# Adaptive layer-norm transformer block with attention and a top-2 expert layer

A Trainium2 kernel in raw Bass, and a series of changes to it. Each change is traced through the code, then its result is given.

The kernel runs NB batches through a software pipeline in which each engine has its own instruction stream and a loop over steps, which the tensor, scalar and vector engines close with `last` and `tail` and Pool with `tail`. The tensor engine makes projections, attention scores, expert products and transposes in eight PSUM banks that are reused throughout. ScalarE takes the exponentials and some copies, the vector engine takes biases, statistics, expert selection and accumulation, and Pool takes most of the first normalisation, the gating and the residual adds after it. Semaphores alone order the engines: each producer adds to a named counter, and most consumers wait for a count derived from the batch and chunk index. SP loads most inputs, restacks most rows for the score matmuls and stores each batch once its residual count has arrived.

## The inputs

The reference program's inputs, by name, type and shape:

~~~text
L0_attn_x: float32 [16, 256, 128]
L0_attn_Wqkv: float32 [128, 384]
L0_attn_bqkv: float32 [384]
L0_attn_r_sigma: float32 []
L0_attn_Wproj: float32 [128, 128]
L0_attn_bproj: float32 [128]
L0_ffn_w_router: float32 [8, 128]
L0_ffn_b_router: float32 [8]
L0_ffn_w_experts: float32 [8, 128, 128]
L0_ffn_b_experts: float32 [8, 128]
L0_c: float32 [16, 128]
L0_wmod: float32 [128, 768]
~~~

## The kernel

This version passes the check below. Parts that the changes do not touch are left out, as marked.

~~~python
from contextlib import ExitStack
import concourse.bass as bass
from concourse import mybir
F32 = mybir.dt.float32
F32R = mybir.dt.float32r
U32 = mybir.dt.uint32
ALU = mybir.AluOpType
ACT = mybir.ActivationFunctionType
AX = mybir.AxisListType
LN_EPS = 1e-5
GATE_MIN = 0.25
def adaln_block(nc, x, w_qkv, b_qkv, sigma, w_proj, b_proj, w_router, b_router, w_experts, b_experts, cond, w_mod, out):
    NB, T, C = x.shape
    P = 128
    NT = T // P
    NE = w_router.shape[0]
    HD = 8
    H = C // HD
    R = 4
    G = H // R
    ROWS = P // R
    VH = 40
    NC = 4
    EC = NE // NC
    STEPS = NE * NT
    NQKV = 3 * C
    NN = 2 * R * 2 * G
    xv = x.rearrange("b (p t) c -> b p (t c)", t=NT)
    ov = out.rearrange("b (p t) c -> b p (t c)", t=NT)
    rb_dram = nc.dram_tensor("rb_rows", [NB, 3 * C], F32).ap()
    with ExitStack() as ctx:
        def sb(name, shape, dt=F32):
            return ctx.enter_context(nc.sbuf_tensor(name, shape, dt))
        def sem(name):
            return ctx.enter_context(nc.semaphore(name))
        scores = ctx.enter_context(nc.psum_tensor("scores", [P, R, NT * T], F32))
        att_ps = ctx.enter_context(nc.psum_tensor("att_ps", [P, 512], F32))
        ffn_ps = ctx.enter_context(nc.psum_tensor("ffn_ps", [P, 512], F32))
        mid_ps = ctx.enter_context(nc.psum_tensor("mid_ps", [P, 512], F32))
        qkv_ps = ctx.enter_context(nc.psum_tensor("qkv_ps", [P, 512], F32))
# ... lines 41 to 214 left out
        def has(b):
            return 0 <= b < NB
        def f_bank(b, c):
            if b <= NB - 4:
                return (qkv_ps, ffn_ps, att_ps if b < NB - 4 else qkv_ps, ffn_ps)[c][:, :]
            if b == NB - 3:
                return (qkv_ps, ffn_ps)[c % 2][:, :]
            if b == NB - 2:
                return (qkv_ps[:, :], scores[:, 0, :], scores[:, 1, :], scores[:, 3, :])[c]
            return (ffn_ps[:, :], att_ps[:, :], qkv_ps[:, :], scores[:, 1, :])[c]
        def x_bank(b):
            return qkv_ps[:, 0:T] if b < 2 else mid_ps[:, T:2 * T]
        def v_bank(b):
            return qkv_ps if b > 0 else ffn_ps
        def p_bank(b):
            return mid_ps if b < NB - 1 else scores[:, 2, :]
# ... lines 231 to 234 left out
        def stacked(b):
            return 16 * (7 * (b // 2 + 1) - (2 if b % 2 == 0 else 0))
        def steps(b, n):
            return STEPS * b + n - (STEPS // 2 if b == NB - 1 else 0)
        hl_f = hl[:, :, :].bitcast(F32)
        st_f = st[:, :, :, :].bitcast(F32)
        np_f = norm_parts[:, :].bitcast(F32)
        block = ctx.enter_context(nc.Block())
        @block.sync
        def _(sp):
            sp.dma_start(c_sb[:, :], cond).then_inc(ld_c, 16)
            sp.dma_start(w_mod_sb[:, 0:2 * C], w_mod[:, 0:2 * C]).then_inc(ld_mod, 16)
            sp.dma_start(x_all[:, 1, :], xv[1]).then_inc(ld_x0, 16)
            sp.dma_start(bq_all[:, :], b_qkv.partition_broadcast(P)).then_inc(ld_bq, 16)
            sp.dma_start(w_mod_sb[:, 2 * C:6 * C], w_mod[:, 2 * C:6 * C]).then_inc(ld_gate, 16)
            sp.dma_start(sig[:, 0:1], sigma.partition_broadcast(1)).then_inc(ld_sig, 16)
            sp.dma_start(we_sb[:, :, :], w_experts.rearrange("e o d -> o e d")).then_inc(ld_we, 16)
            sp.dma_start(wr_sb[:, :], w_router).then_inc(ld_wr, 16)
            sp.dma_start(bp16[:, :], b_proj.partition_broadcast(NB)).then_inc(ld_bp, 16)
            sp.dma_start(wproj_sb[:, :], w_proj).then_inc(ld_proj, 16)
            sp.dma_start(br_all[:, :], b_router.partition_broadcast(P)).then_inc(ld_br, 16)
            sp.dma_start(be_sb[0:NE, :], b_experts).then_inc(ld_be, 16)
            sp.dma_start(be_sb[NE:2 * NE, :], b_experts).then_inc(ld_be, 16)
            def stack(b):
                par = b % 2
                done = st_in[par]
                if b < 2:
                    sp.wait_ge(st_ok[b], 2)
                sp.wait_ge(hi_ok, b + 1)
                sp.dma_start(st_f[0:P:4, par, :, :], hl_f[:, 0:4:2, :]).then_inc(done, 16)
                sp.wait_ge(lo_ok, b + 1)
# ... lines 266 to 276 left out
            def step(k):
                if has(k + 1):
                    stack(k + 1)
                if k == -1:
                    sp.dma_start(x_all[:, 2:4, :], xv[2:4].rearrange("b p n -> p b n")).then_inc(ld_x1, 16)
                    sp.wait_ge(gates_ok, 2)
                    sp.dma_start(rb_dram, rb16[:, :]).then_inc(st_rb, 16)
                    sp.wait_ge(st_rb, 16)
                    sp.dma_start(rb_all[:, 0, :], rb_dram[0].partition_broadcast(P)).then_inc(ld_rb[0], 16)
                if has(k) and has(k + 1):
                    sp.dma_start(rb_all[:, k + 1, :], rb_dram[k + 1].partition_broadcast(P)).then_inc(ld_rb[(k + 1) % 2], 16)
                if k >= 0 and has(k + 4):
                    sp.dma_start(x_all[:, k + 4, :], xv[k + 4]).then_inc(ld_xb[k % 2], 16)
                if has(k - 3):
                    if k - 3 == NB - 1:
                        sp.wait_ge(last_ok, 1)
                    else:
                        sp.wait_ge(res_ok, k - 2)
                    sp.dma_start(ov[k - 3], x_all[:, k - 3, :]).then_inc(stored, 16)
            for k in range(-1, NB + 3):
                step(k)
            sp.wait_ge(stored, 16 * NB)
        @block.gpsimd
        def _(pool):
            nc.gpsimd.memset(ident[:, :], 0.0).then_inc(ident_z, 1)
            pool.wait_ge(ident_z, 1)
            nc.gpsimd.affine_select(out=ident[:, :], in_=ident[:, :], compare_op=ALU.not_equal, fill=1.0, base=0,
                                    pattern=[[-1, P]], channel_multiplier=1).then_inc(ident_ok, 1)
            nc.gpsimd.memset(expo[:, :], -0.5).then_inc(expo_ok, 1)
            nc.gpsimd.memset(eps[:, :], LN_EPS * C).then_inc(expo_ok, 1)
            nc.gpsimd.iota(slot_e[:, :, :, :], [[0, NT], [0, 2], [1, NE]], base=0, channel_multiplier=0,
                           allow_small_or_imprecise_dtypes=True).then_inc(slot_ok, 1)
            pool.wait_ge(expo_ok, 2)
            pool.wait_ge(cols_ok, 1)
            def preset(par, half):
                nc.gpsimd.tensor_copy(st[:, par, :, half * T:(half + 1) * T],
                                      ones_col[:, half:half + 1].unsqueeze(1).broadcast_to([P, G, T])).then_inc(st_ok[par], 1)
            def rsqrt(n, b, par, bn, ve_ok, rstd_ok):
                pool.wait_ge(bn, b + 1)
                nc.gpsimd.tensor_tensor(ve[:, n, :], stats[:, n, par, 2:6:3], eps[:, :], ALU.add).then_inc(ve_ok, 1)
                pool.wait_ge(ve_ok, b + 1)
                nc.gpsimd.tensor_tensor(rstd[:, n, :], ve[:, n, :], expo[:, :], ALU.pow).then_inc(rstd_ok, 1)
            def normalise(b, par):
                pool.wait_ge(rstd1, b + 1)
                for t in range(NT):
                    i = nc.gpsimd.tensor_scalar(xn[:, par, t * C:(t + 1) * C], x_all[:, b, t * C:(t + 1) * C],
                                                stats[:, 0, par, 3 * t + 1:3 * t + 2], rstd[:, 0, t:t + 1], ALU.subtract, ALU.mult)
                i.then_inc(xn_ok, 1)
            def gate(b):
                par = b % 2
                pool.wait_ge(acc_step, STEPS * (b + 1))
                nc.gpsimd.tensor_tensor(gated[:, par, :].rearrange("p (t c) -> p t c", t=NT), acc[:, par, :, :],
                                        rb_all[:, b, 2 * C:3 * C].unsqueeze(1).broadcast_to([P, NT, C]), ALU.mult).then_inc(gated_ok, 1)
                pool.wait_ge(gated_ok, b + 1)
                nc.gpsimd.tensor_tensor(x_all[:, b, :], x_all[:, b, :], gated[:, par, :], ALU.add).then_inc(res_ok, 1)
            def weigh(k):
                par = k % 2
                pool.wait_ge(ld_rb[par], 16 * (k // 2 + 1))
                if k == 0:
                    pool.wait_ge(ld_proj, 16)
                else:
                    pool.wait_ge(proj_ps, k)
                nc.gpsimd.tensor_tensor(wg[:, :], wproj_sb[:, :], rb_all[:, k, 0:C], ALU.mult).then_inc(wg_ok, 1)
                xs = x_all[:, k, :].rearrange("p (t c) -> p t c", t=NT)
                nc.gpsimd.tensor_tensor(xs, xs, rb_all[:, k, C:2 * C].unsqueeze(1).broadcast_to([P, NT, C]), ALU.add).then_inc(xp_ok, 1)
            def step(k):
                par = k % 2
                if k < 0:
                    rsqrt(0, k + 2, par, bn1, ve1, rstd1)
                    if k == -1:
                        normalise(k + 2, par)
                        pool.wait_ge(norm_ok, 1)
                        preset(1, 0)
                        preset(1, 1)
                        nc.gpsimd.memset(vpad[:, 1, :, :, :].rearrange("p t h w -> p (t h w)"), 0.0).then_inc(vpad1_ok, 1)
                if has(k + 1) and k >= 0:
                    pool.wait_ge(qkf_ok, k + 2)
                    nc.gpsimd.tensor_tensor(sq[:, :, :], qkf[:, :, :], qkf[:, :, :], ALU.mult).then_inc(sq_ok, 1)
                    pool.wait_ge(hi_ok, k + 2)
                    nc.gpsimd.tensor_tensor(hl[:, 1:4:2, :], qkf[:, :, :], hl_f[:, 0:4:2, :], ALU.subtract).then_inc(lo_ok, 1)
                if has(k - 1):
                    rsqrt(1, k - 1, (k + 1) % 2, bn2, ve2, rstd2)
                if has(k + 2) and k >= 0:
                    rsqrt(0, k + 2, par, bn1, ve1, rstd1)
                    normalise(k + 2, par)
                if has(k - 3):
                    gate(k - 3)
                if has(k):
                    weigh(k)
            def tail():
                b = NB - 1
                rsqrt(1, b, b % 2, bn2, ve2, rstd2)
                pool.wait_ge(x2n_ok, NB)
                gate(b - 2)
                pool.wait_ge(h2_hi_ok, NB)
                nc.gpsimd.tensor_tensor(h2_lo[:, b % 2, :], h2[:, :], h2_hi[:, b % 2, :].bitcast(F32), ALU.subtract).then_inc(h2_parts, 1)
                q = (b - 1) % 2
                wide = gated[:, q, :].rearrange("p (t c) -> p t c", t=NT)
                for e in range(1, NE // 2):
                    pool.wait_ge(prod_ok, e + 1)
                    if e > 1:
                        pool.wait_ge(sum_ok, e - 1)
                    nc.gpsimd.tensor_tensor(wide, wide if e > 1 else prod[:, 0, :, :], prod[:, e, :, :], ALU.add).then_inc(sum_ok, 1)
                pool.wait_ge(acc_step, steps(b, 0))
                pool.wait_ge(sum_ok, NE // 2 - 1)
                nc.gpsimd.tensor_tensor(wide, wide, acc[:, q, :, :], ALU.add).then_inc(sum_ok, 1)
                pool.wait_ge(sum_ok, NE // 2)
                nc.gpsimd.tensor_tensor(wide, wide, rb_all[:, b - 1, 2 * C:3 * C].unsqueeze(1).broadcast_to([P, NT, C]), ALU.mult).then_inc(gated_ok, 1)
                pool.wait_ge(gated_ok, b)
                nc.gpsimd.tensor_tensor(x_all[:, b - 1, :], x_all[:, b - 1, :], gated[:, q, :], ALU.add).then_inc(res_ok, 1)
            preset(0, 0)
            for k in range(-2, NB):
# ... lines 389 to 391 left out
        def _(act):
            two_sigma = nc.alloc_register(mybir.EngineType.Activation, "two_sigma")
            nc.scalar.dma_start(x_all[:, 0, :], xv[0]).then_inc(ld_x, 16)
            nc.scalar.dma_start(wqkv_sb[:, :], w_qkv).then_inc(ld_qkv, 16)
            nc.scalar.preload_act_table(ACT.Exp)
            act.wait_ge(ct_ps, 1)
            nc.scalar.activation(silu_t[:, 0, :], ffn_ps[:, 0:NB], ACT.Exp, scale=-1.0).then_inc(c_exp, 1)
            def preset():
                act.wait_ge(cols_ok, 1)
                nc.scalar.copy(st[:, 0, :, T:2 * T], ones_col[:, 1:2].unsqueeze(1).broadcast_to([P, G, T])).then_inc(st_ok[0], 1)
            def weights():
                act.wait_ge(ld_qkv, 16)
                for a in range(2):
                    i = nc.scalar.copy(wqk_sb[:, a, :].rearrange("p (r d g) -> p r d g", r=R, d=HD),
                                       wqkv_sb[:, a * C:(a + 1) * C].rearrange("p (r g d) -> p r d g", r=R, g=G))
                i.then_inc(wqk_ok, 1)
            def high_parts():
                act.wait_ge(qkf_ok, 1)
                nc.scalar.copy(hl[:, 0:4:2, :], qkf[:, :, :]).then_inc(hi_ok, 1)
            def norm_high(b):
                act.wait_ge(n_ps, b + 1)
                nc.scalar.copy(norm_hi[norm_tile(b)], qkv_ps[norm_tile(b)]).then_inc(nh_ok, 1)
            def first_low_rows():
                act.wait_ge(lo_ok, 1)
                act.wait_ge(st_ok[0], 2)
                nc.scalar.dma_start(st_f[2:P:4, 0, :, :], hl_f[:, 1:3, :]).then_inc(st_in[0], 16)
            def first_norm_rows():
                act.wait_ge(norm_ok, 1)
                nc.scalar.dma_start(st_f[3:P:16, 0, :, 0:T], np_f[0:NN // 2, :]).then_inc(st_in[0], 16)
            def exp(k, g, half):
# ... lines 422 to 432 left out
            def heads_out(b):
                act.wait_ge(pv_done, G * (b + 1))
                nc.scalar.copy(o_sb[:, :], att_ps[:, 0:T]).then_inc(o_ok, 1)
# ... lines 436 to 441 left out
            def mask_rows(b):
                act.wait_ge(m_ps, b + 1)
                nc.scalar.copy(mask_t[:, :], mid_ps[0:2 * NE, 0:T]).then_inc(m_sb, 1)
# ... lines 445 to 490 left out
                start_acc(b - 2)
                exp(b, 2, 1)
                second_norm(b - 1)
                exp(b, 3, 0)
                exp(b, 3, 1)
            def products(b, c):
                p = EC * (c % (NC // 2)) + NE // 2 * (b - NB + 2)
                act.wait_ge(f_ps, NC * b + c + 1)
                for e in range(EC):
                    for t in range(NT):
                        i = nc.scalar.mul(prod[:, p + e, t, :], f_bank(b, c)[:, (t * EC + e) * C:(t * EC + e + 1) * C],
                                          mask[:, b % 2, t, 0, EC * c + e:EC * c + e + 1].bitcast(F32))
                    i.then_inc(prod_ok, 1)
            def tail():
                b = NB - 1
                mask_rows(b - 1)
                heads_out(b)
                start_acc(b - 1)
                products(b - 1, 0)
                second_norm(b)
                act.wait_ge(h2_ok, NB)
                nc.scalar.copy(h2_hi[:, b % 2, :], h2[:, :]).then_inc(h2_hi_ok, 1)
                products(b - 1, 1)
                mask_rows(b)
                products(b, 2)
                products(b, 3)
            preset()
            weights()
            for k in range(-2, NB - 1):
                step(k)
            last()
            tail()
        @block.vector
        def _(dve):
            v = nc.vector
            def columns():
                v.tensor_reduce(ones_col[:, 0:1], ident[:, 11:P:16], AX.X, ALU.add)
                v.tensor_reduce(ones_col[:, 1:2], ident[:, 3:P:16], AX.X, ALU.add).then_inc(cols_ok, 1)
            def silu():
                dve.wait_ge(c_exp, 1)
                v.tensor_scalar(silu_t[:, 0, :], silu_t[:, 0, :], 1.0, None, ALU.add).then_inc(c_den, 1)
                dve.wait_ge(c_den, 1)
                v.reciprocal(silu_t[:, 1, :], silu_t[:, 0, :]).then_inc(c_rec, 1)
                dve.wait_ge(c_rec, 1)
                v.tensor_tensor(s_t[:, :], ffn_ps[:, 0:NB], silu_t[:, 1, :], ALU.mult).then_inc(c_silu, 1)
            def modulation(n):
                dve.wait_ge((mod_ps, mod2_ps)[n], 1)
# ... lines 538 to 583 left out
            def expert_weights(half):
                if half == 0:
                    dve.wait_ge(wet_ps, 1)
                    v.tensor_copy(wr_t[:, :], att_ps[:, 2 * C:2 * C + NE]).then_inc(wr_sb_ok, 1)
                    v.tensor_copy(we_t[:, 0:512], ffn_ps[:, :])
                else:
                    v.tensor_copy(we_t[:, 512:2 * 512], mid_ps[:, :]).then_inc(wet_sb, 1)
                    dve.wait_ge(be_hi_ok, 1)
                    dve.wait_ge(nw_ok, 3)
                    v.scalar_tensor_tensor(be_parts[:, :], be_hi[:, :].bitcast(F32), be_col[0:2 * NE, :], be_sb[:, :], ALU.mult, ALU.add).then_inc(be_ok, 1)
            def ln_stats(n, b, par, done):
                v.bn_stats(stats[:, n, par, :], x_all[:, b, :].rearrange("p (t c) -> p c t", t=NT)).then_inc(done, 1)
            def experts(b, c):
                q = b % 2
                bank = f_bank(b, c)
                dve.wait_ge(f_ps, NC * b + c + 1)
                for e in range(EC):
                    for t in range(NT):
                        j = NT * (EC * (c if b != NB - 2 else c - NC // 2) + e) + t
                        y = bank[:, (t * EC + e) * C:(t * EC + e + 1) * C]
                        m = mask[:, q, t, 0, EC * c + e:EC * c + e + 1].bitcast(F32)
                        if j < NT and b == NB - 1:
                            dve.wait_ge(gated_ok, b - 1)
                            dve.wait_ge(mask_ok, b + 1)
                            v.tensor_scalar(acc[:, q, t, :], y, m, None, ALU.mult).then_inc(acc_step, 1)
                            continue
                        if j < NT:
                            dve.wait_ge(acc_init, b + 1)
                        else:
                            dve.wait_ge(acc_step, steps(b, j - NT + 1))
                        v.scalar_tensor_tensor(acc[:, q, t, :], y, m, acc[:, q, t, :], ALU.mult, ALU.add).then_inc(acc_step, 1)
            def queries_keys(b):
                dve.wait_ge(qk_ps, b + 1)
                if b == 0:
                    dve.wait_ge(bqk_ok, 1)
                v.tensor_tensor(qkf[:, :, :], qkv_ps[:, :].rearrange("p (a n) -> p a n", a=2),
                                bqk_col[:, :].unsqueeze(2).broadcast_to([P, 2, T]), ALU.add).then_inc(qkf_ok, 1)
            def high_parts(b):
                dve.wait_ge(st_in[(b - 1) % 2], stacked(b - 1))
                v.tensor_tensor(hl[:, 0:4:2, :], qkv_ps[:, :].rearrange("p (a n) -> p a n", a=2),
                                bqk_col[:, :].unsqueeze(2).broadcast_to([P, 2, T]), ALU.add).then_inc(hi_ok, 1)
            def norm_rows(b):
                dve.wait_ge(n_ps, b + 1)
                if b == 0:
                    v.tensor_copy(norm_hi[norm_tile(b)], qkv_ps[norm_tile(b)]).then_inc(nh_ok, 1)
                dve.wait_ge(nh_ok, b + 1)
                if b == 0:
                    dve.wait_ge(nw_ok, 3)
                tile = norm_tile(b)
                v.scalar_tensor_tensor(norm_parts[tile], norm_hi[tile].bitcast(F32), lo_col[tile[0], :], qkv_ps[tile],
                                       ALU.mult, ALU.add).then_inc(norm_ok, 1)
            def values(b):
                dve.wait_ge(v_ps, b + 1)
                if b == 1:
                    dve.wait_ge(vpad1_ok, 1)
                v.tensor_tensor(vpad[:, b % 2, :, :, 0:HD],
                                v_bank(b)[:, 0:NT * C].rearrange("p (t h d) -> p t h d", t=NT, d=HD),
                                bq_all[:, 2 * C:3 * C].rearrange("p (h d) -> p h d", d=HD).unsqueeze(1).broadcast_to([P, NT, H, HD]),
                                ALU.add).then_inc(v_ok, 1)
            def first_residual(b):
                dve.wait_ge(proj_ps, b + 1)
                dve.wait_ge(xp_ok, b + 1)
                v.tensor_tensor(x_all[:, b, :], p_bank(b)[:, 0:NT * C], x_all[:, b, :], ALU.add).then_inc(x1_ok, 1)
            def second_stats(b):
                dve.wait_ge(x1_ok, b + 1)
                ln_stats(1, b, b % 2, bn2)
            def normalise(b):
                par = b % 2
                dve.wait_ge(rstd2, b + 1)
                for t in range(NT):
                    i = v.tensor_scalar(x2n[:, par, t * C:(t + 1) * C], x_all[:, b, t * C:(t + 1) * C],
                                        stats[:, 1, par, 3 * t + 1:3 * t + 2], rstd[:, 1, t:t + 1], ALU.subtract, ALU.mult)
                i.then_inc(x2n_ok, 1)
            def mask_rows(b):
                dve.wait_ge(m_ps, b + 1)
                v.tensor_copy(mask_t[:, :], mid_ps[0:2 * NE, 0:T]).then_inc(m_sb, 1)
            def split_h2(b):
                par = b % 2
                dve.wait_ge(h2_ok, b + 1)
                v.tensor_copy(h2_hi[:, par, :], h2[:, :]).then_inc(h2_hi_ok, 1)
                dve.wait_ge(h2_hi_ok, b + 1)
                v.tensor_tensor(h2_lo[:, par, :], h2[:, :], h2_hi[:, par, :].bitcast(F32), ALU.subtract).then_inc(h2_parts, 1)
            def choose(b):
                dve.wait_ge(r_ps, b + 1)
                if b == 0:
                    dve.wait_ge(ld_br, 16)
                    dve.wait_ge(slot_ok, 1)
                v.tensor_tensor(logit[:, :, :], mid_ps[:, 0:NT * NE].rearrange("p (t e) -> p t e", t=NT),
                                br_all[:, :].unsqueeze(1).broadcast_to([P, NT, NE]), ALU.add).then_inc(logit_ok, 1)
                dve.wait_ge(logit_ok, b + 1)
                for t in range(NT):
                    i = v.max(top[:, t, :], logit[:, t, :])
                i.then_inc(top_ok, 1)
                dve.wait_ge(top_ok, b + 1)
                for t in range(NT):
                    i = v.max_index(topi[:, t, :], top[:, t, :], logit[:, t, :])
                i.then_inc(topi_ok, 1)
                dve.wait_ge(topi_ok, b + 1)
                v.tensor_tensor(eq[:, :, :, :], slot_e[:, :, :, :], topi[:, :, 0:2].unsqueeze(3).broadcast_to([P, NT, 2, NE]),
                                ALU.is_equal).then_inc(eq_ok, 1)
                dve.wait_ge(eq_ok, b + 1)
                v.tensor_tensor(mask[:, b % 2, :, :, :], eq[:, :, 0:1, :].broadcast_to([P, NT, 2, NE]),
                                eq[:, :, 1:2, :].broadcast_to([P, NT, 2, NE]), ALU.add).then_inc(mask_ok, 1)
# ... lines 687 to 697 left out
            def step(k):
# ... lines 699 to 710 left out
                if k == -1:
                    first_parts()
                    norm_rows(0)
                    values(0)
                    modulation(1)
                    gate_rows()
                    expert_weights(0)
                    queries_keys(1)
                    high_parts(1)
                    expert_weights(1)
                    return
                if k == -2:
                    return
                if has(k + 1):
                    if k > 0:
                        queries_keys(k + 1)
                        high_parts(k + 1)
                if has(k - 2):
                    choose(k - 2)
                if has(k - 3):
                    experts(k - 3, 2)
                if has(k + 1):
                    norm_rows(k + 1)
                if has(k - 1):
                    first_residual(k - 1)
                if has(k - 1):
                    second_stats(k - 1)
                if has(k + 2):
                    first_stats(k + 2)
                if has(k - 2):
                    mask_rows(k - 2)
# ... lines 742 to 751 left out
                if has(k - 2):
                    experts(k - 2, 0)
            def last():
                b = NB - 1
                experts(b - 3, 1)
                choose(b - 2)
                experts(b - 3, 2)
                first_residual(b - 1)
                second_stats(b - 1)
                split_h2(b - 2)
                normalise(b - 1)
                experts(b - 3, 3)
                experts(b - 2, 0)
                choose(b - 1)
                split_h2(b - 1)
                experts(b - 2, 1)
                experts(b - 2, 2)
            def tail():
                b = NB - 1
                first_residual(b)
                second_stats(b)
                experts(b - 2, 3)
                normalise(b)
                experts(b - 1, 2)
                choose(b)
                experts(b - 1, 3)
                experts(b, 0)
                experts(b, 1)
                par = b % 2
                dve.wait_ge(last_ps, 1)
                dve.wait_ge(acc_step, steps(b, STEPS // 2))
                wide = acc[:, par, :, :].rearrange("p t c -> p (t c)")
                v.tensor_tensor(wide, wide, b_bank(b), ALU.add).then_inc(last_step, 1)
                dve.wait_ge(last_step, 1)
                v.tensor_tensor(acc[:, par, :, :], acc[:, par, :, :], rb_all[:, b, 2 * C:3 * C].unsqueeze(1).broadcast_to([P, NT, C]),
                                ALU.mult).then_inc(last_step, 1)
                dve.wait_ge(last_step, 2)
                v.tensor_tensor(x_all[:, b, :], x_all[:, b, :], wide, ALU.add).then_inc(last_ok, 1)
            dve.wait_ge(ident_ok, 1)
            columns()
            v.memset(vpad[:, 0, :, :, :].rearrange("p t h w -> p (t h w)"), 0.0).then_inc(vpad_ok, 1)
            for k in range(-2, NB - 1):
                step(k)
            last()
            tail()
        @block.tensor
        def _(pe):
            def warm_up(n, w=P, bank=None):
                for _ in range(n):
                    pe.matmul(scores[:, R - 1, 0:w] if bank is None else bank[:, 0:w], ident[:, :], ident[:, 0:w], start=True, stop=True)
            def modulation():
                pe.wait_ge(ident_ok, 1)
                warm_up(3)
                warm_up(1, P // 2)
                pe.wait_ge(ld_c, 16)
                pe.transpose(ffn_ps[:, 0:NB], c_sb[:, :], ident[0:NB, 0:NB]).then_inc(ct_ps, 1)
                warm_up(3)
                pe.wait_ge(c_silu, 1)
                pe.wait_ge(ld_mod, 16)
                for m in range(2):
                    i = pe.matmul(mid_ps[:, m * NB:(m + 1) * NB], w_mod_sb[:, m * C:(m + 1) * C], s_t[:, :], start=True, stop=True)
                i.then_inc(mod_ps, 1)
            def more_modulation():
# ... lines 815 to 822 left out
            def expert_weights():
                pe.wait_ge(ld_we, 16)
                pe.wait_ge(ld_wr, 16)
                pe.wait_ge(mod2_sb, 2)
                pe.wait_ge(v_ok, 1)
                for e in range(NE):
                    pe.transpose((ffn_ps, mid_ps)[e // 4][:, (e % 4) * C:(e % 4 + 1) * C], we_sb[:, e, :], ident[:, :])
                pe.transpose(att_ps[:, 2 * C:2 * C + NE], wr_sb[:, :], ident[0:NE, 0:NE]).then_inc(wet_ps, 1)
            def qk_scores(k, g):
                n = G * k + g
                par = k % 2
                if g == 0:
                    pe.wait_ge(st_in[par], stacked(k))
                if n > 0:
                    pe.wait_ge(exp_a, n)
                else:
                    pe.wait_ge(g_step, 4)
                for t in range(NT):
                    for r in range(R):
                        rows = slice(r * ROWS, (r + 1) * ROWS)
                        if t == 0 and r == 2 and n > 0:
                            pe.wait_ge(exp_b, n)
                        i = pe.matmul(scores[:, r, t * T:(t + 1) * T], st[rows, par, g, t * P:(t + 1) * P],
                                      st[rows, par, g, T:2 * T], start=True, stop=True)
                        if t == NT - 1 and r % 2 == 1:
                            i.then_inc((qk_a, qk_b)[r // 2], 1)
            def pv(b, g, halves=range(NT)):
                if 0 in halves:
                    pe.wait_ge(exp_a, G * b + g + 1)
                    pe.wait_ge(exp_b, G * b + g + 1)
                    if g == 0:
                        pe.wait_ge(v_ok, b + 1)
                        if b > 0:
                            pe.wait_ge(o_ok, b)
                            if 3 <= b < NB - 1:
                                pe.wait_ge(acc_step, STEPS * (b - 3) + 3 * EC * NT)
                        else:
                            pe.wait_ge(wr_sb_ok, 1)
                for t in halves:
                    for r in range(R):
                        heads = vpad[:, b % 2, t, r * G:(r + 1) * G, :].rearrange("p h w -> p (h w)")
                        i = pe.matmul(att_ps[r * ROWS:(r + 1) * ROWS, 0:T], heads[:, g * ROWS:(g + 1) * ROWS],
                                      probs[:, g, r, t * T:(t + 1) * T], start=(g == 0 and t == 0), stop=(g == G - 1 and t == NT - 1))
                if NT - 1 in halves:
                    i.then_inc(pv_done, 1)
            def strips(n=R):
                return [slice(j * (P // n), (j + 1) * (P // n)) for j in range(n)]
            def qk_rows(b):
                pe.wait_ge(h1_ok, b + 1)
                if b >= 4:
                    pe.wait_ge(acc_step, STEPS * (b - 4) + EC * NT)
                elif b >= 2:
                    pe.wait_ge(v_ok, b)
                if b == 0:
                    pe.wait_ge(wqk_ok, 1)
                for a in range(2):
                    for m in strips():
                        i = pe.matmul(qkv_ps[m, a * T:(a + 1) * T], wqk_sb[:, a, m], h1[:, :], start=True, stop=True)
                i.then_inc(qk_ps, 1)
            def values(b):
                if b > 0:
                    pe.wait_ge(norm_ok, b + 1)
                for t in range(NT):
                    tokens = h1[:, t * P:(t + 1) * P]
                    for m in strips():
                        i = pe.matmul(v_bank(b)[m, t * C:(t + 1) * C], tokens[:, m], wqkv_sb[:, 2 * C:3 * C], start=True, stop=True)
                i.then_inc(v_ps, 1)
            def norms(b):
                pe.wait_ge(sq_ok, b + 1)
                if b == 0:
                    pe.wait_ge(nw_ok, 3)
                else:
                    pe.wait_ge(hi_ok, b + 1)
                rows, tokens = norm_tile(b)
                n = tokens.stop
                for j in range(rows.stop // ROWS):
                    a, t = j % 2, j // 2
                    i = pe.matmul(qkv_ps[j * ROWS:(j + 1) * ROWS, tokens], nw[:, :, :, :].rearrange("p r i g -> p (r i g)"),
                                  sq[:, a, t * n:(t + 1) * n], start=True, stop=True)
                i.then_inc(n_ps, 1)
            def turn_x(b):
                pe.wait_ge(xn_ok, b + 1)
                if b == 1:
                    pe.wait_ge(v_ok, b)
                    pe.wait_ge(norm_ok, b)
                elif b > 3:
                    pe.wait_ge(acc_init, b - 3)
                for t in range(NT):
                    i = pe.transpose(x_bank(b)[:, t * P:(t + 1) * P], xn[:, b % 2, t * C:(t + 1) * C], ident[:, :])
                i.then_inc(xt_ps, 1)
# ... lines 913 to 931 left out
            def router(b):
                pe.wait_ge(h2_ok, b + 1)
                for t in range(NT):
                    tokens = h2[:, t * P:(t + 1) * P]
                    for m in strips(R if b < NB - 1 else 1):
                        i = pe.matmul(mid_ps[m, t * NE:(t + 1) * NE], tokens[:, m], wr_t[:, :], start=True, stop=True)
                i.then_inc(r_ps, 1)
            def turn_mask(b):
                if b == 0:
                    pe.wait_ge(ident_r_ok, 1)
                pe.wait_ge(mask_ok, b + 1)
                if b < NB - 2:
                    pe.wait_ge(x1_ok, b + 2)
                for t in range(NT):
                    i = pe.transpose(mid_ps[0:2 * NE, t * P:(t + 1) * P].bitcast(F32R),
                                     mask[:, b % 2, t, :, :].rearrange("p a e -> p (a e)"), ident_r[:, :])
                i.then_inc(m_ps, 1)
# ... lines 949 to 957 left out
            def last_sum():
                for e in range(NE // 2):
                    pe.wait_ge(prod_ok, NE // 2 + e + 1)
                    i = pe.matmul(b_bank(NB - 1), ident[:, :], prod[:, NE // 2 + e, :, :].rearrange("p t c -> p (t c)"),
                                  start=False, stop=e == NE // 2 - 1)
                i.then_inc(last_ps, 1)
            def experts(b, c):
                if c == 0:
                    pe.wait_ge(h2_parts, b + 1)
                    if b == 0:
                        pe.wait_ge(we_ok, 1)
                if b <= NB - 4 and c == 0:
                    pe.wait_ge(v_ok, b + 4)
                elif b <= NB - 4 and c == 2 and b < NB - 4:
                    pe.wait_ge(o_ok, b + 3)
                elif b <= NB - 4 and c == 1:
                    if b > 0:
                        pe.wait_ge(acc_step, steps(b, 0))
                elif b <= NB - 3:
                    pe.wait_ge(acc_step, steps(b, (c - 1) * EC * NT))
                elif b == NB - 2 and c == 0:
                    pe.wait_ge(acc_step, steps(b - 1, 3 * EC * NT))
                elif b == NB - 1 and c == 3:
                    pe.wait_ge(acc_step, steps(b - 1, EC * NT))
                for t in range(NT):
                    dst = f_bank(b, c)[:, t * EC * C:(t + 1) * EC * C]
                    hi, lo = h2_hi[:, b % 2, t * P:(t + 1) * P], h2_lo[:, b % 2, t * P:(t + 1) * P]
                    es = slice(c * EC * C, (c + 1) * EC * C)
                    pe.matmul(dst, hi, we_hi[:, es], start=True, stop=False)
                    pe.matmul(dst, lo, we_hi[:, es], start=False, stop=False)
                    i = pe.matmul(dst, hi, we_lo[:, es], start=False, stop=True)
                i.then_inc(f_ps, 1)
            def last_experts(part):
                b = NB - 1
                if part == 0:
                    pe.wait_ge(h2_hi_ok, b + 1)
                    pe.wait_ge(acc_step, steps(b - 1, 0))
                    pe.wait_ge(prod_ok, EC)
                else:
                    pe.wait_ge(h2_parts, b + 1)
                for c in range(NC - 1):
                    for t in range(NT):
                        dst = f_bank(b, c)[:, t * EC * C:(t + 1) * EC * C]
                        hi, lo = h2_hi[:, b % 2, t * P:(t + 1) * P], h2_lo[:, b % 2, t * P:(t + 1) * P]
                        es = slice(c * EC * C, (c + 1) * EC * C)
                        if part == 0:
                            pe.matmul(dst, hi, we_hi[:, es], start=t == 0, stop=False)
                            pe.matmul(dst, hi, we_lo[:, es], start=False, stop=False)
                        else:
                            i = pe.matmul(dst, lo, we_hi[:, es], start=False, stop=t == NT - 1)
                    if part == 1:
                        i.then_inc(f_ps, 1)
            def start():
                qk_rows(0)
                values(0)
                warm_up(2)
                norms(0)
                more_modulation()
                warm_up(2)
                turn_x(1)
                expert_weights()
            def step(k):
                if k == -1:
                    start()
                    return
                if k == -2:
                    turn_x(0)
                    warm_up(2)
                    return
                qk_scores(k, 0)
                if has(k + 1):
                    qk_rows(k + 1)
                if has(k - 1):
                    pv(k - 1, 2, (1,))
                if has(k - 1):
                    pv(k - 1, 3)
                if has(k - 2):
                    router(k - 2)
                if has(k + 1):
                    norms(k + 1)
                qk_scores(k, 1)
                if k == 0:
                    pe.wait_ge(wr_sb_ok, 1)
                    warm_up(3, P, att_ps)
                if has(k - 3):
                    experts(k - 3, 2)
                    experts(k - 3, 3)
                if k == 0:
                    warm_up(2, P, att_ps)
                qk_scores(k, 2)
                if has(k - 1):
                    project(k - 1)
                pv(k, 0)
                if has(k + 1):
                    values(k + 1)
                if has(k - 2):
                    turn_mask(k - 2)
                pv(k, 1)
                if has(k - 2):
                    expert_bias(k - 2)
                qk_scores(k, 3)
                pv(k, 2, (0,))
                if has(k - 2):
                    experts(k - 2, 0)
                if has(k - 1):
                    turn_x2(k - 1)
                if has(k + 2):
                    turn_x(k + 2)
                if has(k - 2):
                    experts(k - 2, 1)
            def last():
                b = NB - 1
                qk_scores(b, 0)
                pv(b - 1, 2, (1,))
                router(b - 2)
                pv(b - 1, 3)
                experts(b - 3, 2)
                qk_scores(b, 1)
                project(b - 1)
                experts(b - 3, 3)
                turn_mask(b - 2)
                qk_scores(b, 2)
                pv(b, 0)
                expert_bias(b - 2)
                experts(b - 2, 0)
                turn_x2(b - 1)
# ... lines 1084 to 1090 left out
            def tail():
                b = NB - 1
                pv(b, 3)
                expert_bias(b - 1)
                project(b)
                experts(b - 2, 3)
                experts(b - 1, 0)
                experts(b - 1, 1)
                experts(b - 1, 2)
                turn_x2(b)
                experts(b - 1, 3)
                router(b)
                last_experts(0)
                last_experts(1)
                turn_mask(b)
                experts(b, 3)
                expert_bias(b)
                last_sum()
            modulation()
            for k in range(-2, NB - 1):
                step(k)
            last()
            tail()
_INS = ['L0_attn_x', 'L0_attn_Wqkv', 'L0_attn_bqkv', 'L0_attn_r_sigma', 'L0_attn_Wproj', 'L0_attn_bproj',
        'L0_ffn_w_router', 'L0_ffn_b_router', 'L0_ffn_w_experts', 'L0_ffn_b_experts', 'L0_c', 'L0_wmod']
def kernel(**inputs):
# ... lines 1117 to 1122 left out
    for name in _INS:
# ... lines 1124 to 1127 left out
        args.append(nc.dram_tensor(f"in_{name}_dram", a.shape, _mybir.dt.from_np(a.dtype), kind="ExternalInput").ap())
    shape = inputs['L0_attn_x'].shape
    args.append(nc.dram_tensor("out_dram", shape, _mybir.dt.float32, kind="ExternalOutput").ap())
# ... lines 1131 to 1134 left out
~~~

## The check

Each version is built for the chip and then run in the instruction-level simulator with its race detector on. The run must end, and the outputs must be finite and agree with the reference within bounds. A version can fail by a data race (a PSUM bank conflict among them), a semaphore race, a deadlock, NaN or inf, wrong values, a read of memory that it has not written, or a refusal by the build. The simulator fills memory that was never written with NaN and refuses most reads of bytes that still belong to an earlier tile.

## Change 1, to the kernel above

~~~diff
--- before.py
+++ after.py
@@ -494,7 +494,7 @@
                 exp(b, 3, 0)
                 exp(b, 3, 1)
             def products(b, c):
-                p = EC * (c % (NC // 2)) + NE // 2 * (b - NB + 2)
+                p = EC * (c - NC // 2) + NE // 2 * (b - NB + 2)
                 act.wait_ge(f_ps, NC * b + c + 1)
                 for e in range(EC):
                     for t in range(NT):
@@ -506,11 +506,11 @@
                 mask_rows(b - 1)
                 heads_out(b)
                 start_acc(b - 1)
-                products(b - 1, 0)
                 second_norm(b)
                 act.wait_ge(h2_ok, NB)
                 nc.scalar.copy(h2_hi[:, b % 2, :], h2[:, :]).then_inc(h2_hi_ok, 1)
-                products(b - 1, 1)
+                products(b - 1, 2)
+                products(b - 1, 3)
                 mask_rows(b)
                 products(b, 2)
                 products(b, 3)
@@ -599,7 +599,7 @@
                 dve.wait_ge(f_ps, NC * b + c + 1)
                 for e in range(EC):
                     for t in range(NT):
-                        j = NT * (EC * (c if b != NB - 2 else c - NC // 2) + e) + t
+                        j = NT * (EC * c + e) + t
                         y = bank[:, (t * EC + e) * C:(t * EC + e + 1) * C]
                         m = mask[:, q, t, 0, EC * c + e:EC * c + e + 1].bitcast(F32)
                         if j < NT and b == NB - 1:
@@ -620,8 +620,8 @@
                                 bqk_col[:, :].unsqueeze(2).broadcast_to([P, 2, T]), ALU.add).then_inc(qkf_ok, 1)
             def high_parts(b):
                 dve.wait_ge(st_in[(b - 1) % 2], stacked(b - 1))
-                v.tensor_tensor(hl[:, 0:4:2, :], qkv_ps[:, :].rearrange("p (a n) -> p a n", a=2),
-                                bqk_col[:, :].unsqueeze(2).broadcast_to([P, 2, T]), ALU.add).then_inc(hi_ok, 1)
+                dve.wait_ge(qkf_ok, b + 1)
+                v.tensor_copy(hl[:, 0:4:2, :], qkf[:, :, :]).then_inc(hi_ok, 1)
             def norm_rows(b):
                 dve.wait_ge(n_ps, b + 1)
                 if b == 0:
@@ -716,23 +716,22 @@
                     gate_rows()
                     expert_weights(0)
                     queries_keys(1)
-                    high_parts(1)
                     expert_weights(1)
                     return
                 if k == -2:
                     return
+                if has(k - 2):
+                    choose(k - 2)
                 if has(k + 1):
                     if k > 0:
                         queries_keys(k + 1)
-                        high_parts(k + 1)
-                if has(k - 2):
-                    choose(k - 2)
+                    high_parts(k + 1)
                 if has(k - 3):
                     experts(k - 3, 2)
+                if has(k - 1):
+                    first_residual(k - 1)
                 if has(k + 1):
                     norm_rows(k + 1)
-                if has(k - 1):
-                    first_residual(k - 1)
                 if has(k - 1):
                     second_stats(k - 1)
                 if has(k + 2):
@@ -772,9 +771,9 @@
                 second_stats(b)
                 experts(b - 2, 3)
                 normalise(b)
-                experts(b - 1, 2)
+                experts(b - 1, 0)
                 choose(b)
-                experts(b - 1, 3)
+                experts(b - 1, 1)
                 experts(b, 0)
                 experts(b, 1)
                 par = b % 2
@@ -796,9 +795,9 @@
             tail()
         @block.tensor
         def _(pe):
-            def warm_up(n, w=P, bank=None):
+            def warm_up(n, w=P):
                 for _ in range(n):
-                    pe.matmul(scores[:, R - 1, 0:w] if bank is None else bank[:, 0:w], ident[:, :], ident[:, 0:w], start=True, stop=True)
+                    pe.matmul(scores[:, R - 1, 0:w], ident[:, :], ident[:, 0:w], start=True, stop=True)
             def modulation():
                 pe.wait_ge(ident_ok, 1)
                 warm_up(3)
@@ -891,8 +890,6 @@
                 pe.wait_ge(sq_ok, b + 1)
                 if b == 0:
                     pe.wait_ge(nw_ok, 3)
-                else:
-                    pe.wait_ge(hi_ok, b + 1)
                 rows, tokens = norm_tile(b)
                 n = tokens.stop
                 for j in range(rows.stop // ROWS):
@@ -978,7 +975,7 @@
                 elif b == NB - 2 and c == 0:
                     pe.wait_ge(acc_step, steps(b - 1, 3 * EC * NT))
                 elif b == NB - 1 and c == 3:
-                    pe.wait_ge(acc_step, steps(b - 1, EC * NT))
+                    pe.wait_ge(prod_ok, EC)
                 for t in range(NT):
                     dst = f_bank(b, c)[:, t * EC * C:(t + 1) * EC * C]
                     hi, lo = h2_hi[:, b % 2, t * P:(t + 1) * P], h2_lo[:, b % 2, t * P:(t + 1) * P]
@@ -991,8 +988,7 @@
                 b = NB - 1
                 if part == 0:
                     pe.wait_ge(h2_hi_ok, b + 1)
-                    pe.wait_ge(acc_step, steps(b - 1, 0))
-                    pe.wait_ge(prod_ok, EC)
+                    pe.wait_ge(acc_step, steps(b - 1, EC * NT))
                 else:
                     pe.wait_ge(h2_parts, b + 1)
                 for c in range(NC - 1):
@@ -1025,33 +1021,28 @@
                     warm_up(2)
                     return
                 qk_scores(k, 0)
+                if has(k - 1):
+                    pv(k - 1, 2, (1,))
+                if has(k - 2):
+                    router(k - 2)
+                if has(k - 1):
+                    pv(k - 1, 3)
                 if has(k + 1):
                     qk_rows(k + 1)
-                if has(k - 1):
-                    pv(k - 1, 2, (1,))
-                if has(k - 1):
-                    pv(k - 1, 3)
-                if has(k - 2):
-                    router(k - 2)
-                if has(k + 1):
-                    norms(k + 1)
                 qk_scores(k, 1)
-                if k == 0:
-                    pe.wait_ge(wr_sb_ok, 1)
-                    warm_up(3, P, att_ps)
                 if has(k - 3):
                     experts(k - 3, 2)
                     experts(k - 3, 3)
-                if k == 0:
-                    warm_up(2, P, att_ps)
-                qk_scores(k, 2)
                 if has(k - 1):
                     project(k - 1)
+                if has(k + 1):
+                    norms(k + 1)
+                qk_scores(k, 2)
+                if has(k - 2):
+                    turn_mask(k - 2)
                 pv(k, 0)
                 if has(k + 1):
                     values(k + 1)
-                if has(k - 2):
-                    turn_mask(k - 2)
                 pv(k, 1)
                 if has(k - 2):
                     expert_bias(k - 2)
~~~

This change makes `high_parts` copy from `qkf`, drops the `hi_ok` wait in `norms`, reorders the step, and swaps which chunks of the next-to-last batch go through `products` and `experts`. Two things are to be checked: whether `norms` writes `qkv_ps` only after its last read by `queries_keys`, and whether the final batch's matmuls overwrite `qkv_ps` and `scores[:, 1, :]` only after their new readers finish.

`norms(b)` waits `pe.wait_ge(sq_ok, b + 1)`. For b of 1 and up, Pool makes that count by squaring `qkf` behind `pool.wait_ge(qkf_ok, k + 2)`, where k + 1 is b. `qkf_ok` reaches b + 1 when `queries_keys(b)` completes, and that instruction reads `qkv_ps`. `high_parts` now reads `qkf` behind its own `qkf_ok` wait, so no read of the projected columns is pending when `norms` writes. Batch 0 never took the removed branch.

EC and NT are 2, so a chunk is four `acc_step` counts or two `prod_ok` counts. For batch NB - 2 the vector engine now reads chunks 0 and 1, with j from 0 to 7, and `products` reads chunks 2 and 3. `last_experts(0)` waits for `steps(b - 1, EC * NT)`, which is 16(NB - 2) + 4, so the four reads of `qkv_ps` are over. `experts(b, 3)` waits for `prod_ok` at 2. The first two counts come from `products(b - 1, 2)`, the reader of `scores[:, 1, :]`. Both overwrites follow their readers. In the reordered step the two engines keep one order: `router`, `qk_rows`, `experts(k - 3, 2)`, `project` and `norms` on the tensor engine, and `choose`, `queries_keys`, `experts(k - 3, 2)`, `first_residual` and `norm_rows` on the vector engine.

Verdict: it passes the check.

Result: the version passed the check.

## Change 2, on top of change 1

~~~diff
--- before.py
+++ after.py
@@ -221,7 +221,7 @@
                 return (qkv_ps, ffn_ps)[c % 2][:, :]
             if b == NB - 2:
                 return (qkv_ps[:, :], scores[:, 0, :], scores[:, 1, :], scores[:, 3, :])[c]
-            return (ffn_ps[:, :], att_ps[:, :], qkv_ps[:, :], scores[:, 1, :])[c]
+            return (ffn_ps[:, :], att_ps[:, :], qkv_ps[:, :], scores[:, 0, :])[c]
         def x_bank(b):
             return qkv_ps[:, 0:T] if b < 2 else mid_ps[:, T:2 * T]
         def v_bank(b):
@@ -244,8 +244,8 @@
         def _(sp):
             sp.dma_start(c_sb[:, :], cond).then_inc(ld_c, 16)
             sp.dma_start(w_mod_sb[:, 0:2 * C], w_mod[:, 0:2 * C]).then_inc(ld_mod, 16)
+            sp.dma_start(bq_all[:, :], b_qkv.partition_broadcast(P)).then_inc(ld_bq, 16)
             sp.dma_start(x_all[:, 1, :], xv[1]).then_inc(ld_x0, 16)
-            sp.dma_start(bq_all[:, :], b_qkv.partition_broadcast(P)).then_inc(ld_bq, 16)
             sp.dma_start(w_mod_sb[:, 2 * C:6 * C], w_mod[:, 2 * C:6 * C]).then_inc(ld_gate, 16)
             sp.dma_start(sig[:, 0:1], sigma.partition_broadcast(1)).then_inc(ld_sig, 16)
             sp.dma_start(we_sb[:, :, :], w_experts.rearrange("e o d -> o e d")).then_inc(ld_we, 16)
@@ -343,9 +343,10 @@
                 par = k % 2
                 if k < 0:
                     rsqrt(0, k + 2, par, bn1, ve1, rstd1)
+                    if k == -2:
+                        preset(0, 1)
                     if k == -1:
                         normalise(k + 2, par)
-                        pool.wait_ge(norm_ok, 1)
                         preset(1, 0)
                         preset(1, 1)
                         nc.gpsimd.memset(vpad[:, 1, :, :, :].rearrange("p t h w -> p (t h w)"), 0.0).then_inc(vpad1_ok, 1)
@@ -366,7 +367,6 @@
             def tail():
                 b = NB - 1
                 rsqrt(1, b, b % 2, bn2, ve2, rstd2)
-                pool.wait_ge(x2n_ok, NB)
                 gate(b - 2)
                 pool.wait_ge(h2_hi_ok, NB)
                 nc.gpsimd.tensor_tensor(h2_lo[:, b % 2, :], h2[:, :], h2_hi[:, b % 2, :].bitcast(F32), ALU.subtract).then_inc(h2_parts, 1)
@@ -396,9 +396,6 @@
             nc.scalar.preload_act_table(ACT.Exp)
             act.wait_ge(ct_ps, 1)
             nc.scalar.activation(silu_t[:, 0, :], ffn_ps[:, 0:NB], ACT.Exp, scale=-1.0).then_inc(c_exp, 1)
-            def preset():
-                act.wait_ge(cols_ok, 1)
-                nc.scalar.copy(st[:, 0, :, T:2 * T], ones_col[:, 1:2].unsqueeze(1).broadcast_to([P, G, T])).then_inc(st_ok[0], 1)
             def weights():
                 act.wait_ge(ld_qkv, 16)
                 for a in range(2):
@@ -514,7 +511,6 @@
                 mask_rows(b)
                 products(b, 2)
                 products(b, 3)
-            preset()
             weights()
             for k in range(-2, NB - 1):
                 step(k)
@@ -795,16 +791,19 @@
             tail()
         @block.tensor
         def _(pe):
-            def warm_up(n, w=P):
+            def warm_up(n):
                 for _ in range(n):
-                    pe.matmul(scores[:, R - 1, 0:w], ident[:, :], ident[:, 0:w], start=True, stop=True)
+                    pe.matmul(scores[:, R - 1, 0:P], ident[:, :], ident[:, :], start=True, stop=True)
+            def fill(n):
+                pe.wait_ge(wr_sb_ok, 1)
+                for _ in range(n):
+                    pe.matmul(att_ps[:, 0:P], ident[:, :], ident[:, :], start=True, stop=True)
             def modulation():
                 pe.wait_ge(ident_ok, 1)
                 warm_up(3)
-                warm_up(1, P // 2)
                 pe.wait_ge(ld_c, 16)
                 pe.transpose(ffn_ps[:, 0:NB], c_sb[:, :], ident[0:NB, 0:NB]).then_inc(ct_ps, 1)
-                warm_up(3)
+                warm_up(4)
                 pe.wait_ge(c_silu, 1)
                 pe.wait_ge(ld_mod, 16)
                 for m in range(2):
@@ -971,11 +970,11 @@
                     if b > 0:
                         pe.wait_ge(acc_step, steps(b, 0))
                 elif b <= NB - 3:
-                    pe.wait_ge(acc_step, steps(b, (c - 1) * EC * NT))
+                    pe.wait_ge(acc_step, steps(b, 0 if c == 0 else (c - 1) * EC * NT) if c < 2 else steps(b, (c - 1) * EC * NT))
                 elif b == NB - 2 and c == 0:
                     pe.wait_ge(acc_step, steps(b - 1, 3 * EC * NT))
-                elif b == NB - 1 and c == 3:
-                    pe.wait_ge(prod_ok, EC)
+                elif b == NB - 1 and c != 1:
+                    pe.wait_ge(acc_step, (steps(b - 2, STEPS), 0, steps(b - 1, EC * NT), steps(b - 1, 2 * EC * NT))[c])
                 for t in range(NT):
                     dst = f_bank(b, c)[:, t * EC * C:(t + 1) * EC * C]
                     hi, lo = h2_hi[:, b % 2, t * P:(t + 1) * P], h2_lo[:, b % 2, t * P:(t + 1) * P]
@@ -1006,10 +1005,8 @@
             def start():
                 qk_rows(0)
                 values(0)
-                warm_up(2)
                 norms(0)
                 more_modulation()
-                warm_up(2)
                 turn_x(1)
                 expert_weights()
             def step(k):
@@ -1018,7 +1015,7 @@
                     return
                 if k == -2:
                     turn_x(0)
-                    warm_up(2)
+                    warm_up(1)
                     return
                 qk_scores(k, 0)
                 if has(k - 1):
@@ -1091,9 +1088,10 @@
                 turn_x2(b)
                 experts(b - 1, 3)
                 router(b)
-                last_experts(0)
-                last_experts(1)
+                experts(b, 0)
+                experts(b, 1)
                 turn_mask(b)
+                experts(b, 2)
                 experts(b, 3)
                 expert_bias(b)
                 last_sum()
~~~

This change moves one `st` preset to the Pool engine, drops some waits and warm-ups, and replaces the `last_experts` calls with `experts` calls, chunk 3 now in `scores[:, 0, :]`. Two things are to be checked: whether `st_ok[0]` still reaches 2 before the rows it guards are filled, and whether each final-batch chunk overwrites its bank only after that bank's last reader.

Pool issues `preset(0, 0)` before its loop and `preset(0, 1)` in step -2. Each adds 1 to `st_ok[0]`, making 2 with both halves written. `pool.wait_ge(cols_ok, 1)` precedes both, so `ones_col` is ready. The `rsqrt` between them waits on `bn1` and on Pool's own `ve1`, not on `st`. `stack(0)` and `first_low_rows` still wait for 2 before their DMAs. The dropped `norm_ok` wait stood before the presets of `st` half 1 and the memset of `vpad` half 1, and `stack(1)` still waits for `st_ok[1]` at 2 and `values(1)` for `vpad1_ok`.

For batch b = NB - 1, chunk 0 enters `ffn_ps` at 16(NB - 2) counts, after the reads of `experts(b - 2, 3)`. Chunk 1 enters `att_ps`, last read by `heads_out(b)`. ScalarE issues that before the `h2_hi` copy, Pool waits for `h2_hi_ok` at NB before raising `h2_parts`, and chunk 0 has waited for `h2_parts`. Chunk 2 enters `qkv_ps` four counts later, after `experts(b - 1, 0)`. Chunk 3 enters `scores[:, 0, :]` at eight, after `experts(b - 1, 1)`.

On the vector engine `choose(b)` stands between those two calls. It needs `router(b)`, which precedes all four chunks, so every count arrives. The dropped `x2n_ok` wait marks `normalise(b)`, which reads `x_all[:, b, :]` and writes `x2n`; `gate(b - 2)` touches neither and keeps its own `acc_step` wait.

Verdict: it passes the check.

Result: the version passed the check.

## Change 3, on top of change 2

~~~diff
--- before.py
+++ after.py
@@ -288,10 +288,7 @@
                 if k >= 0 and has(k + 4):
                     sp.dma_start(x_all[:, k + 4, :], xv[k + 4]).then_inc(ld_xb[k % 2], 16)
                 if has(k - 3):
-                    if k - 3 == NB - 1:
-                        sp.wait_ge(last_ok, 1)
-                    else:
-                        sp.wait_ge(res_ok, k - 2)
+                    sp.wait_ge(res_ok, k - 2)
                     sp.dma_start(ov[k - 3], x_all[:, k - 3, :]).then_inc(stored, 16)
             for k in range(-1, NB + 3):
                 step(k)
@@ -503,10 +500,10 @@
                 mask_rows(b - 1)
                 heads_out(b)
                 start_acc(b - 1)
+                products(b - 1, 2)
                 second_norm(b)
                 act.wait_ge(h2_ok, NB)
                 nc.scalar.copy(h2_hi[:, b % 2, :], h2[:, :]).then_inc(h2_hi_ok, 1)
-                products(b - 1, 2)
                 products(b - 1, 3)
                 mask_rows(b)
                 products(b, 2)
@@ -750,10 +747,10 @@
                 b = NB - 1
                 experts(b - 3, 1)
                 choose(b - 2)
-                experts(b - 3, 2)
+                split_h2(b - 2)
                 first_residual(b - 1)
                 second_stats(b - 1)
-                split_h2(b - 2)
+                experts(b - 3, 2)
                 normalise(b - 1)
                 experts(b - 3, 3)
                 experts(b - 2, 0)
@@ -781,7 +778,7 @@
                 v.tensor_tensor(acc[:, par, :, :], acc[:, par, :, :], rb_all[:, b, 2 * C:3 * C].unsqueeze(1).broadcast_to([P, NT, C]),
                                 ALU.mult).then_inc(last_step, 1)
                 dve.wait_ge(last_step, 2)
-                v.tensor_tensor(x_all[:, b, :], x_all[:, b, :], wide, ALU.add).then_inc(last_ok, 1)
+                v.tensor_tensor(x_all[:, b, :], x_all[:, b, :], wide, ALU.add).then_inc(res_ok, 1)
             dve.wait_ge(ident_ok, 1)
             columns()
             v.memset(vpad[:, 0, :, :, :].rearrange("p t h w -> p (t h w)"), 0.0).then_inc(vpad_ok, 1)
@@ -983,25 +980,6 @@
                     pe.matmul(dst, lo, we_hi[:, es], start=False, stop=False)
                     i = pe.matmul(dst, hi, we_lo[:, es], start=False, stop=True)
                 i.then_inc(f_ps, 1)
-            def last_experts(part):
-                b = NB - 1
-                if part == 0:
-                    pe.wait_ge(h2_hi_ok, b + 1)
-                    pe.wait_ge(acc_step, steps(b - 1, EC * NT))
-                else:
-                    pe.wait_ge(h2_parts, b + 1)
-                for c in range(NC - 1):
-                    for t in range(NT):
-                        dst = f_bank(b, c)[:, t * EC * C:(t + 1) * EC * C]
-                        hi, lo = h2_hi[:, b % 2, t * P:(t + 1) * P], h2_lo[:, b % 2, t * P:(t + 1) * P]
-                        es = slice(c * EC * C, (c + 1) * EC * C)
-                        if part == 0:
-                            pe.matmul(dst, hi, we_hi[:, es], start=t == 0, stop=False)
-                            pe.matmul(dst, hi, we_lo[:, es], start=False, stop=False)
-                        else:
-                            i = pe.matmul(dst, lo, we_hi[:, es], start=False, stop=t == NT - 1)
-                    if part == 1:
-                        i.then_inc(f_ps, 1)
             def start():
                 qk_rows(0)
                 values(0)
@@ -1059,9 +1037,9 @@
                 pv(b - 1, 2, (1,))
                 router(b - 2)
                 pv(b - 1, 3)
-                experts(b - 3, 2)
                 qk_scores(b, 1)
                 project(b - 1)
+                experts(b - 3, 2)
                 experts(b - 3, 3)
                 turn_mask(b - 2)
                 qk_scores(b, 2)
~~~

This change signals the last batch's residual on `res_ok` instead of `last_ok`, reorders `products`, `split_h2` and `experts` calls near the end, and deletes `last_experts`. Two things are to be checked: whether each `res_ok` count the stores wait for implies that the stored batch's `x_all` is complete, and whether the reordered calls in `last` and `tail` wait only on work that can still proceed.

Pool adds one to `res_ok` per batch: batches 0 to NB - 4 in its loop, NB - 3 by `gate(b - 2)` in `tail`, and NB - 2 by the last add of `tail`, which makes NB - 1. The diff adds a second producer, the vector engine's final add for batch NB - 1. SP stores batch NB - 2 after `sp.wait_ge(res_ok, k - 2)`, a wait for NB - 1.

The vector add waits for `last_step` at 2, behind `last_ps` and `acc_step`. In the printed lines the latest Pool counts that it depends on are `gated_ok` at NB - 2 and `h2_parts` at NB, both raised before Pool sums batch NB - 2. Nothing orders it after Pool's add into `x_all[:, b - 1, :]`. With `res_ok` at NB - 2, the vector count can arrive first and satisfy SP, so the store can read batch NB - 2 before its residual is complete.

The reordered calls can proceed: `experts(b - 1, 2)` precedes `turn_x2(b)`, and `experts(b - 3, 2)` waits only for counts from chunk 0. The shared counter is the fault.

Verdict: it fails with a semaphore race.

Result: the version failed with a semaphore race.

~~~text
SemaphoreRace: DVE (I-2495) increments semaphore 205:res_ok from 15 to 16 and is not ordered after SP (I-284)'s wait for it >= 15, which can be met by Pool (I-674) (incremented it to 15) and also by this update: on hardware the wait may pass after either.
~~~

## Change 4, on top of change 1

~~~diff
--- before.py
+++ after.py
@@ -366,7 +366,6 @@
             def tail():
                 b = NB - 1
                 rsqrt(1, b, b % 2, bn2, ve2, rstd2)
-                pool.wait_ge(x2n_ok, NB)
                 gate(b - 2)
                 pool.wait_ge(h2_hi_ok, NB)
                 nc.gpsimd.tensor_tensor(h2_lo[:, b % 2, :], h2[:, :], h2_hi[:, b % 2, :].bitcast(F32), ALU.subtract).then_inc(h2_parts, 1)
~~~

This change removes the Pool engine's wait for `x2n_ok` to reach `NB` before `gate(b - 2)` in `tail`. Two things are to be checked: whether `gate(b - 2)` is ordered by `acc_step` after the last write of the `acc` half it reads, and whether its writes to `gated` and `x_all[:, b - 2, :]` are ordered against all other accesses without that wait.

For batch NB - 3, `gate` waits `pool.wait_ge(acc_step, STEPS * (b + 1))`, which is 16(NB - 2). Batches 0 to NB - 3 give sixteen counts each, in order, on the vector engine, and `experts(b - 2, 3)` in its `tail` gives the last four. Every write of that `acc` half is then done. The next writer of the half is `experts(b, 0)`, which waits for `gated_ok` at b - 1, the count that this gate's multiply supplies.

In the printed lines only Pool touches `gated`, the wait on `gated_ok` separates multiply from add, and the later sums use `q = (b - 1) % 2`, the other half. The vector engine's `last` and `tail` normalise only batches NB - 2 and NB - 1, so its reads of `x_all[:, b - 2, :]` lie in the loop, ahead of the final four counts. The store waits for `res_ok` at NB - 2, which the add supplies. `x2n_ok` at NB marks `normalise(b)`, which reads `x_all[:, b, :]` and writes `x2n`; this gate touches neither.

Verdict: it passes the check.

Result: the version passed the check.

## Change 5, on top of change 2

~~~diff
--- before.py
+++ after.py
@@ -750,10 +750,10 @@
                 b = NB - 1
                 experts(b - 3, 1)
                 choose(b - 2)
-                experts(b - 3, 2)
+                split_h2(b - 2)
                 first_residual(b - 1)
                 second_stats(b - 1)
-                split_h2(b - 2)
+                experts(b - 3, 2)
                 normalise(b - 1)
                 experts(b - 3, 3)
                 experts(b - 2, 0)
@@ -983,25 +983,6 @@
                     pe.matmul(dst, lo, we_hi[:, es], start=False, stop=False)
                     i = pe.matmul(dst, hi, we_lo[:, es], start=False, stop=True)
                 i.then_inc(f_ps, 1)
-            def last_experts(part):
-                b = NB - 1
-                if part == 0:
-                    pe.wait_ge(h2_hi_ok, b + 1)
-                    pe.wait_ge(acc_step, steps(b - 1, EC * NT))
-                else:
-                    pe.wait_ge(h2_parts, b + 1)
-                for c in range(NC - 1):
-                    for t in range(NT):
-                        dst = f_bank(b, c)[:, t * EC * C:(t + 1) * EC * C]
-                        hi, lo = h2_hi[:, b % 2, t * P:(t + 1) * P], h2_lo[:, b % 2, t * P:(t + 1) * P]
-                        es = slice(c * EC * C, (c + 1) * EC * C)
-                        if part == 0:
-                            pe.matmul(dst, hi, we_hi[:, es], start=t == 0, stop=False)
-                            pe.matmul(dst, hi, we_lo[:, es], start=False, stop=False)
-                        else:
-                            i = pe.matmul(dst, lo, we_hi[:, es], start=False, stop=t == NT - 1)
-                    if part == 1:
-                        i.then_inc(f_ps, 1)
             def start():
                 qk_rows(0)
                 values(0)
~~~

This change swaps `split_h2(b - 2)` and `experts(b - 3, 2)` around the residual and statistics in the vector engine's `last`, and deletes `last_experts`. Two things are to be checked: whether `h2` is ready and the `h2_hi` and `h2_lo` halves are free when `split_h2(b - 2)` runs, and whether the later `acc_step` increments still let the tensor engine reach what `first_residual(b - 1)` awaits.

In the vector engine's `last`, `choose(b - 2)` precedes the moved `split_h2(b - 2)` and waits for `r_ps` at NB - 2. `router(b - 2)` makes that count only after `h2_ok` reaches NB - 2, so the split's own wait is already met. Its halves last held batch NB - 5. `experts(b - 3, 1)`, at the head of `last`, waits for `f_ps` at 4(NB - 4) + 2, beyond every count of batch NB - 5. Matmuls complete in program order, so those reads are over.

`experts(b - 3, 2)` supplies counts 9 to 12 of batch NB - 4, now after `first_residual(b - 1)`. Ahead of `project(b - 1)`, the tensor engine's `last` has one printed `acc_step` wait, `experts(b - 3, 2)` for count 4, which chunk 0 gave in the loop. The projection goes to `mid_ps`, which no `f_bank` names. `experts(b - 3, 3)` needs count 8, from chunk 1. The delayed read of `qkv_ps` still precedes `experts(b - 2, 0)`, which waits for 16(NB - 3). `tail` calls `experts`, not `last_experts`.

Verdict: it passes the check.

Result: the version passed the check.
